# A change to a kernel

A Trainium2 kernel in raw Bass. Each change is traced through the code before it is run; then its result is given, and at the end why.

## The inputs

From the reference program:

~~~python
kernel_name = 'mk_conv_preact_d1_conv_nchw128_r4_0f927a'
~~~

The reference program's inputs, by name, type and shape:

~~~text
x: float32 [2, 32, 64, 64]
L0_conv_e0b0c1: float32 [32, 32, 3, 3]
L0_conv_e0b0c2: float32 [32, 32, 3, 3]
L0_conv_e0b1c1: float32 [32, 32, 3, 3]
L0_conv_e0b1c2: float32 [32, 32, 3, 3]
L0_conv_e1b0c1: float32 [32, 32, 3, 3]
L0_conv_e1b0c2: float32 [32, 32, 3, 3]
L0_conv_e1b0ds: float32 [32, 32, 1, 1]
L0_conv_e1b1c1: float32 [32, 32, 3, 3]
L0_conv_e1b1c2: float32 [32, 32, 3, 3]
L0_conv_e2b0c1: float32 [32, 32, 3, 3]
L0_conv_e2b0c2: float32 [32, 32, 3, 3]
L0_conv_e2b0ds: float32 [32, 32, 1, 1]
L0_conv_e2b1c1: float32 [32, 32, 3, 3]
L0_conv_e2b1c2: float32 [32, 32, 3, 3]
L0_conv_dec0w: float32 [32, 32, 2, 2]
L0_conv_dec1w: float32 [32, 32, 2, 2]
~~~

## The kernel

This version passes the check below. Parts that the changes do not touch are left out, as marked.

~~~python
from contextlib import ExitStack
from concourse import mybir
F32 = mybir.dt.float32
F32R = mybir.dt.float32r
BF16 = mybir.dt.bfloat16
ACT = mybir.ActivationFunctionType
ALU = mybir.AluOpType
IMAGES, CH, SIDE = 2, 32, 64
P = 4 * CH
BLOCKS = [SIDE // 2, SIDE // 4, SIDE // 8]
FRONT = [2, 2, 1]
EVEN_ROWS = [f + b + 1 for f, b in zip(FRONT, BLOCKS)]
EVEN_COLS = [38, 22, 12]
ODD_ROWS = [b + 1 for b in BLOCKS]
ODD_COLS = [b + 2 for b in BLOCKS]
BN_SCALE = float(1.0 / (1.0 + 0.001) ** 0.5)
GN_EPS = 1e-5
BANK = 512
BANKS = 8
STATS = 6
STATS_ROWS = [(0, 10), (10, 12), (22, 10)]
VALUES = STATS * len(STATS_ROWS)
NORM_ROWS = [(0, 12), (12, 20)]
WARM_UP = [18, 11]
FILL = 2
LEAD = 1
LAST_ORDER = [(0, 0), (1, 0), (2, 0), (0, 1), (1, 1), (3, 0), (2, 1), (3, 1), (4, 0), (5, 0), (6, 0), (4, 1), (5, 1),
              (7, 0), (6, 1), (7, 1)]
RAW_SLOTS = 4
RELU_SLOTS = 4
WEIGHTS = [
# ... lines 32 to 38 left out
STAGE_NAMES = [w[0] for w in WEIGHTS if not w[0].endswith("ds")]
STAGE = {name: s for s, name in enumerate(STAGE_NAMES)}
W_INDEX = {name: k for k, (name, _, _) in enumerate(WEIGHTS)}
WHOLE = [(1, 1), (1, 2), (2, 1), (2, 2), (0, 0)]
SIDES = [(0, 0, 2 * CH, 2 * CH, (0, 1)), (0, 2 * CH, 2 * CH, 2 * CH, (0, 2)),
         (1, 0, CH, CH, (1, 0)), (1, CH, 3 * CH, CH, (1, 0)),
         (1, 2 * CH, CH, CH, (2, 0)), (1, 3 * CH, 3 * CH, CH, (2, 0))]
SIDES_BY_ACT = {(1, 0): 2, (1, 1): 2, (2, 0): 3, (2, 1): 2}
class Stage:
    def __init__(self, name, kind, level, rows, residual=None, shortcut=None):
        self.name, self.kind, self.level, self.rows = name, kind, level, rows
        self.residual, self.shortcut = residual, shortcut
        self.together = level == 2 or kind in ("dec0", "dec1")
        self.direct = level > 0
        self.from_bank = self.direct and kind == "even"
        if kind in ("dec0", "dec1"):
            self.total = 2 if kind == "dec0" else 8
            return
        self.total = ODD_ROWS[level] if kind in ("odd", "down") else BLOCKS[level]
STAGES = [
    Stage("e0b0c1", "odd", 0, 11),
    Stage("e0b0c2", "even", 0, 16, residual="normed"),
    Stage("e0b1c1", "odd", 0, 11),
    Stage("e0b1c2", "even", 0, 16, residual="block0"),
    Stage("e1b0c1", "down", 1, 17),
    Stage("e1b0c2", "even", 1, 16, shortcut="e1b0ds"),
    Stage("e1b1c1", "odd", 1, 17),
    Stage("e1b1c2", "even", 1, 16, shortcut="identity"),
    Stage("e2b0c1", "down", 2, 9),
    Stage("e2b0c2", "even", 2, 8, shortcut="e2b0ds"),
    Stage("e2b1c1", "odd", 2, 9),
    Stage("e2b1c2", "even", 2, 8, shortcut="identity"),
    Stage("dec0w", "dec0", 1, 1),
    Stage("dec1w", "dec1", 0, 1),
]
SPLIT_ROWS = 2 * ODD_ROWS[1] + 1
SPLIT_COLS = 20
RELU_WIDTH = STAGES[0].rows * ODD_COLS[0]
class Piece:
    def __init__(self, stage, index, images, row, rows):
        self.stage, self.index, self.images, self.row, self.rows = stage, index, images, row, rows
def cut_pieces():
    pieces = []
    for s, stage in enumerate(STAGES):
        for images in [range(IMAGES)] if stage.together else [range(i, i + 1) for i in range(IMAGES)]:
            for row in range(0, stage.total, stage.rows):
                pieces.append(Piece(s, len(pieces), images, row, min(stage.rows, stage.total - row)))
    return pieces
PIECES = cut_pieces()
def last_piece(stage, images, last_row):
    return max(p.index for p in PIECES if p.stage == stage and p.images[0] <= images[-1]
               and images[0] <= p.images[-1] and p.row <= last_row)
def last_row_read(piece):
    stage = STAGES[piece.stage]
    end = piece.row + piece.rows - 1
    if stage.kind == "odd":
        return min(end, BLOCKS[stage.level] - 1)
    if stage.kind == "down":
        return min(2 * end, BLOCKS[stage.level - 1] - 1)
    if stage.kind == "even":
        return end + 1
    return BLOCKS[2] - 1 if stage.kind == "dec0" else piece.row // 4
def build(nc, x, consts, weights, out):
    ctx = ExitStack()
    with ctx:
        def sb(name, shape, dt=F32):
            return ctx.enter_context(nc.sbuf_tensor(name, shape, dt))
        def sem(name):
            return ctx.enter_context(nc.semaphore(name))
# ... lines 108 to 114 left out
        even2 = sb("even2", [P, 2, IMAGES, EVEN_ROWS[2], EVEN_COLS[2]], F32R)
        odd0 = sb("odd0", [P, 2, IMAGES, ODD_ROWS[0], ODD_COLS[0]], F32R)
        odd2 = sb("odd2", [P, 2, IMAGES, ODD_ROWS[2], ODD_COLS[2]], F32R)
        corner2 = sb("corner2", [P, 2, IMAGES, BLOCKS[2], BLOCKS[2]], F32R)
        split0 = sb("split0", [P, 2, IMAGES, 2, SPLIT_ROWS, SPLIT_COLS], F32R)
        even0_size = 2 * IMAGES * EVEN_ROWS[0] * EVEN_COLS[0]
        odd1_size, corner1_size = 2 * IMAGES * ODD_ROWS[1] * ODD_COLS[1], 2 * IMAGES * BLOCKS[1] ** 2
        shared = sb("shared", [P, max(even0_size, 3 * odd1_size + corner1_size)], F32R)
        even0 = shared[:, 0:even0_size].rearrange("p (h i r c) -> p h i r c", h=2, i=IMAGES, r=EVEN_ROWS[0])
        sides_1 = shared[:, 0:2 * odd1_size].rearrange("p (s h i r c) -> p s h i r c", s=2, h=2, i=IMAGES,
                                                       r=ODD_ROWS[1])
        odd1 = shared[:, 2 * odd1_size:3 * odd1_size].rearrange("p (h i r c) -> p h i r c", h=2, i=IMAGES,
                                                                r=ODD_ROWS[1])
        corner1 = shared[:, 3 * odd1_size:3 * odd1_size + corner1_size].rearrange(
            "p (h i r c) -> p h i r c", h=2, i=IMAGES, r=BLOCKS[1])
        even = [even0, even1[:], even2[:]]
        odd = [odd0[:], odd1, odd2[:]]
        corner = [corner1, corner2[:]]
        sides_flat = shared[:, 0:8 * ODD_ROWS[2] * ODD_COLS[2]]
        sides = [None, sides_1, sides_flat.rearrange("p (s h i r c) -> p s h i r c", s=2, h=2, i=IMAGES,
                                                     r=ODD_ROWS[2])]
        up = shared[:, 3 * odd1_size:3 * odd1_size + corner1_size].rearrange("p (h q n) -> p h q n", h=2, q=2)
        inside = [sb(f"inside{v}", [P, IMAGES if v == 2 else 1, ODD_ROWS[v], ODD_COLS[v]]) for v in range(3)]
        zeros = sb("zeros", [P, BANK // 2], BF16)
        relu = sb("relu", [P, RELU_SLOTS, RELU_WIDTH])
        raw = sb("raw", [P, RAW_SLOTS, max(m for _, m, _ in WEIGHTS), P])
        w_sb = [sb(f"w_{n}", [P, 2, m, P], F32R) for n, m, _ in WEIGHTS]
        same_channel = sb("same_channel", [P, P + 4])
        quad_mask = same_channel[:, P:P + 4]
        eye_r = sb("eye_r", [P, P], F32R)
        stats = sb("stats", [P, IMAGES, VALUES])
        moments = sb("moments", [P, IMAGES, 2])
        eps4 = sb("eps4", [P, 2])
        scratch = sb("scratch", [P, IMAGES, 8])
        psum = ctx.enter_context(nc.psum_tensor("psum", [P, BANKS, BANK], F32))
        const_loaded = sem("const_loaded")
        eye_loaded = sem("eye_loaded")
        x_loaded = [[sem(f"x_loaded{i}_{h}") for h in range(len(STATS_ROWS))] for i in range(IMAGES)]
        w_loaded = [sem(f"w_loaded_{n}") for n, _, _ in WEIGHTS]
        zeros_set = sem("zeros_set")
        eye_ready = sem("eye_ready")
# ... lines 156 to 170 left out
        w_lo = sem("w_lo")
        summed = sem("summed")
        relu_ready = sem("relu_ready")
        hi_ready = sem("hi_ready")
        lo_ready = sem("lo_ready")
        lo_kept = sem("lo_kept")
        hi_direct = sem("hi_direct")
        lo_direct = sem("lo_direct")
        up_lo_second = sem("up_lo_second")
        sides_by_act = sem("sides_by_act")
        sides_by_dve = sem("sides_by_dve")
        corner_ready = sem("corner_ready")
        skip1_ready = sem("skip1_ready")
        skip0_scaled = sem("skip0_scaled")
        skip0_added = sem("skip0_added")
        skip0_ready = sem("skip0_ready")
        result_ready = sem("result_ready")
        stored = sem("stored")
        def wait_w_lo(engine, k):
            if k == 0:
                engine.wait_ge(w_lo_first, 2)
            else:
                engine.wait_ge(w_lo, k)
        def even_inside(level, half, images, row, rows):
            f, b = FRONT[level], BLOCKS[level]
            at = even[level][:, half, images[0]:images[-1] + 1, f + row:f + row + rows, f:f + b]
            return at if len(images) > 1 else at[:, 0]
        def split_inside(half, image, row, rows):
            at = split0[:, half, image, :, row + 2:row + 2 + rows, 1:1 + BLOCKS[1]]
            return at.rearrange("p b r c -> p r c b")
        def made_by(piece, half):
            stage = STAGES[piece.stage]
            if piece is DEC0[1] and half:
                return up_lo_second
            if stage.direct:
                return lo_direct if half else hi_direct
            if half == 0:
                return hi_ready
            return lo_ready if stage.residual is None else lo_kept
        def wait_half(engine, index, half):
            signal = made_by(PIECES[index], half)
            engine.wait_ge(signal, sum(made_by(p, half) is signal for p in PIECES[:index + 1]))
        def wait_relu(engine, index):
            if STAGES[PIECES[index].stage].from_bank:
                wait_half(engine, index, 1)
            else:
                engine.wait_ge(relu_ready, sum(not STAGES[p.stage].from_bank for p in PIECES[:index + 1]))
        def bank_of(piece):
            return psum[:, piece.index % BANKS, :]
        def blocks_in(flat, piece):
            stage = STAGES[piece.stage]
            cols = ODD_COLS[stage.level] if stage.kind in ("odd", "down") else BLOCKS[stage.level]
            count = len(piece.images)
            if count == 1:
                return flat[:, 0:piece.rows * cols].rearrange("p (r c) -> p r c", c=cols)
            return flat[:, 0:count * piece.rows * cols].rearrange("p (i r c) -> p i r c", i=count, c=cols)
        def fp32_of(piece):
            if STAGES[piece.stage].kind == "dec0":
                return relu[:, piece.index % RELU_SLOTS, 0:256]
            if STAGES[piece.stage].residual is not None:
                return block0[:, piece.images[0], piece.row:piece.row + piece.rows, :]
            return blocks_in(relu[:, piece.index % RELU_SLOTS, :], piece)
        def split_of(piece, half):
            stage = STAGES[piece.stage]
            if stage.kind == "dec0":
                return up[:, half, piece.row]
            if stage.kind in ("odd", "down"):
                at = odd[stage.level][:, half, piece.images[0]:piece.images[-1] + 1,
                                      piece.row:piece.row + piece.rows, :]
                return at if len(piece.images) > 1 else at[:, 0]
            if stage.name == "e0b1c2":
                return split_inside(half, piece.images[0], piece.row, piece.rows)
            return even_inside(stage.level, half, piece.images, piece.row, piece.rows)
        def up_lo(engine, piece, signal):
            wait_relu(engine, piece.index)
            wait_half(engine, piece.index, 0)
            engine.tensor_tensor(split_of(piece, 1), fp32_of(piece), split_of(piece, 0).bitcast(F32),
                                 ALU.subtract).then_inc(signal, 1)
        def side_copy(level, image, copy):
            side, to, start, count, (sy, sx) = copy
            f = FRONT[level - 1] - 2
            if level == 1:
                source = split0[start:start + count, :, image, sx % 2, sy:sy + 2 * ODD_ROWS[1] - 1:2,
                                sx // 2:sx // 2 + ODD_COLS[1]]
            else:
                source = even[level - 1][start:start + count, :, image, f + sy:f + sy + 2 * ODD_ROWS[level] - 1:2,
                                         f + sx:f + sx + 2 * ODD_COLS[level] - 1:2]
            return sides[level][to:to + count, side, :, image], source.bitcast(F32)
        def source_of_level(level, image):
            return last_piece(STAGE["e0b1c2" if level == 1 else "e1b1c2"], [image], BLOCKS[level - 1] - 1)
        LEVEL0 = [p for p in PIECES if STAGES[p.stage].level == 0 and STAGES[p.stage].kind != "dec1"]
        LAST = [p for p in PIECES if STAGES[p.stage].kind == "dec1"]
        DEC0 = [p for p in PIECES if STAGES[p.stage].kind == "dec0"]
        spare = result[:].rearrange("p n c -> p (n c)")
        scaled = spare[:, 0:4 * P].rearrange("p (m c) -> p m c", m=4)
        eye = spare[:, 4 * P:5 * P]
        spread = spare[:, 5 * P:5 * P + IMAGES * 4 * VALUES].rearrange("p (i q s) -> p i q s", i=IMAGES, q=4)
        block = ctx.enter_context(nc.Block())
        @block.sync
        def _(sp):
            def load_x(image):
                for n, (row, rows) in enumerate(STATS_ROWS):
                    sp.dma_start(x_sb[:, image, row:row + rows, :],
                                 x[:, image, row:row + rows, :]).then_inc(x_loaded[image][n], 16)
            load_x(0)
            sp.dma_start(same_channel[:], consts[:, 0:P + 4]).then_inc(const_loaded, 16)
            for k, (name, products, _) in enumerate(WEIGHTS):
                if k >= RAW_SLOTS:
                    wait_w_lo(sp, k - RAW_SLOTS)
# ... lines 280 to 285 left out
            for first, count in stores:
                sp.wait_ge(result_ready, first + count)
                sp.dma_start(out[:, first:first + count], result[:, first:first + count]).then_inc(stored, 16)
            sp.wait_ge(stored, 16 * len(stores))
        @block.gpsimd
        def _(pool):
            for v in range(3):
# ... lines 293 to 295 left out
                pool.memset(maps[:, :, f + b:, :], 0.0)
                pool.memset(maps[:, :, f:f + b, 0:f], 0.0)
                pool.memset(maps[:, :, f:f + b, f + b:], 0.0).then_inc(zeros_set, 1)
            planes = split0[:].bitcast(F32).rearrange("p h i b r c -> p (h i b) r c")
            pool.memset(planes[:, :, 0:2, :], 0.0)
            pool.memset(planes[:, :, 2 + BLOCKS[0]:, :], 0.0)
            pool.memset(planes[:, :, 2:2 + BLOCKS[0], 0:1], 0.0)
            pool.memset(planes[:, :, 2:2 + BLOCKS[0], 1 + BLOCKS[1]:], 0.0).then_inc(zeros_set, 1)
            pool.wait_ge(w_scaled, 1)
            pool.wait_ge(w_hi, 1)
            for half in range(2):
                at = slice(2 * half, 2 * half + 2)
                pool.tensor_tensor(w_sb[0][:, 1, at], scaled[:, at], w_sb[0][:, 0, at].bitcast(F32),
                                   ALU.subtract).then_inc(w_lo_first, 1)
            for image in range(IMAGES):
                row, rows = NORM_ROWS[1]
                pool.wait_ge(norm_ready, (image + 1) * len(NORM_ROWS))
                pool.wait_ge(norm_hi, image + 1)
                pool.tensor_tensor(even_inside(0, 1, [image], row, rows), normed[:, image, row:row + rows, :],
                                   even_inside(0, 0, [image], row, rows).bitcast(F32),
                                   ALU.subtract).then_inc(norm_lo, 1)
            for piece in LEVEL0:
                if STAGES[piece.stage].residual is None:
                    wait_half(pool, piece.index, 0)
                    pool.tensor_tensor(split_of(piece, 1), fp32_of(piece), split_of(piece, 0).bitcast(F32),
                                       ALU.subtract).then_inc(lo_ready, 1)
            for image in range(IMAGES):
                pool.wait_ge(skip0_scaled, image + 1)
                pool.tensor_tensor(normed[:, image], normed[:, image], x_sb[:, image], ALU.add).then_inc(skip0_added, 1)
            wait_half(pool, source_of_level(2, IMAGES - 1), 1)
            for q in range(4):
                i, j = q // 2, q % 2
                hi, lo = [even_inside(1, half, range(IMAGES), 0, BLOCKS[1])[:, :, i::2, j::2].bitcast(F32)
                          for half in range(2)]
                last = pool.tensor_tensor(skip1[:, i, :, j], hi, lo, ALU.add)
            last.then_inc(skip1_ready, 1)
            up_lo(pool, DEC0[1], up_lo_second)
        @block.scalar
        def _(act):
            def weights_hi(k):
                _, products, scale = WEIGHTS[k]
                act.wait_ge(w_loaded[k], 16)
                act.activation(w_sb[k][:, 0], raw[:, k % RAW_SLOTS, 0:products, :], ACT.Copy,
                               scale=scale).then_inc(w_hi, 1)
            def gather_corners(level, image, quadrants=range(4)):
                f, b = FRONT[level - 1], BLOCKS[level - 1]
                for q in quadrants:
                    i, j = q // 2, q % 2
                    if level == 1:
                        source = split0[0:CH, :, image, j, 2 + i:2 + b:2, 1:1 + BLOCKS[1]]
                    else:
                        source = even[level - 1][0:CH, :, image, f + i:f + b:2, f + j:f + b:2]
                    target = corner[level - 1][CH * q:CH * q + CH, :, image]
                    last = act.activation(target, source.bitcast(F32), ACT.Copy)
                if quadrants[-1] == 3:
                    last.then_inc(corner_ready, 1)
            def gather_sides(level, image):
                wait_half(act, source_of_level(level, image), 1)
                for copy in SIDES[:SIDES_BY_ACT[level, image]]:
                    target, source = side_copy(level, image, copy)
                    last = act.activation(target, source, ACT.Copy)
                last.then_inc(sides_by_act, 1)
            act.wait_ge(ground_set, 1)
            act.activation(scratch[:, 0, 7:8], eps4[:, 0:1], ACT.Sqrt)
            weights_hi(0)
            for image in range(IMAGES):
                act.wait_ge(moments_ready, image + 1)
                act.activation(scratch[:, image, 0:1], moments[:, image, 1:2], ACT.Sqrt,
                               bias=eps4[:, 0:1], scale=4.0).then_inc(deviation, 1)
                if image == 0:
                    act.activation(scaled, raw[:, 0, 0:4, :], ACT.Copy, scale=BN_SCALE).then_inc(w_scaled, 1)
                act.wait_ge(scale_ready, image + 1)
                if image == 0:
                    act.wait_ge(zeros_set, 3)
                row, rows = NORM_ROWS[1]
                act.activation(even_inside(0, 0, [image], row, rows), x_sb[:, image, row:row + rows, :],
                               ACT.Identity, bias=scratch[:, image, 6:7],
                               scale=scratch[:, image, 5:6]).then_inc(norm_hi, 1)
            act.wait_ge(eye_loaded, 16)
            act.activation(eye_r[:], eye, ACT.Copy).then_inc(eye_ready, 1)
            for piece in LEVEL0:
                wait_relu(act, piece.index)
                whole = fp32_of(piece)
                if STAGES[piece.stage].name == "e0b1c2":
                    whole = whole.rearrange("p r (c b) -> p r c b", b=2)
                act.activation(split_of(piece, 0), whole, ACT.Relu).then_inc(hi_ready, 1)
                if piece.index + 1 < len(WEIGHTS):
                    weights_hi(piece.index + 1)
# ... lines 384 to 390 left out
            for image in range(IMAGES):
                act.activation(normed[:, image], block0[:, image], ACT.Relu, scale=BN_SCALE).then_inc(skip0_scaled, 1)
            for image in range(IMAGES):
                gather_sides(2, image)
                gather_corners(2, image)
            for image in range(IMAGES):
                act.wait_ge(skip0_added, image + 1)
                for q in range(4):
                    for i in range(2):
# ... lines 400 to 405 left out
        def _(dve):
            steps = [0]
            def step(instruction):
                steps[0] += 1
                instruction.then_inc(norm_step, 1)
                dve.wait_ge(norm_step, steps[0])
            def weights_lo(k):
                _, products, scale = WEIGHTS[k]
                dve.wait_ge(w_hi, k + 1)
                dve.scalar_tensor_tensor(out=w_sb[k][:, 1], in0=raw[:, k % RAW_SLOTS, 0:products, :], scalar=scale,
                                         in1=w_sb[k][:, 0].bitcast(F32), op0=ALU.mult,
                                         op1=ALU.subtract).then_inc(w_lo, 1)
            def norm(image):
                for n, (row, rows) in enumerate(STATS_ROWS):
# ... lines 420 to 441 left out
                dve.tensor_scalar(even_inside(0, 0, [image], row, rows), x_sb[:, image, row:row + rows, :], mean,
                                  s[:, 5:6], ALU.subtract, ALU.mult).then_inc(norm_hi_first, 1)
                dve.tensor_scalar(s[:, 6:7], s[:, 5:6], mean, -1.0, ALU.mult, ALU.mult).then_inc(scale_ready, 1)
                for n, (row, rows) in enumerate(NORM_ROWS):
                    dve.tensor_scalar(normed[:, image, row:row + rows, :], x_sb[:, image, row:row + rows, :], mean,
                                      s[:, 5:6], ALU.subtract, ALU.mult).then_inc(norm_ready, 1)
                    if n == 0:
                        dve.wait_ge(norm_ready, image * len(NORM_ROWS) + 1)
                        dve.wait_ge(norm_hi_first, image + 1)
                        dve.tensor_tensor(even_inside(0, 1, [image], row, rows), normed[:, image, row:row + rows, :],
                                          even_inside(0, 0, [image], row, rows).bitcast(F32),
                                          ALU.subtract).then_inc(norm_lo_first, 1)
            dve.memset(zeros[:], 0.0)
            dve.memset(eps4[:], 4.0 * GN_EPS).then_inc(ground_set, 1)
# ... lines 456 to 474 left out
            for piece in PIECES[:DEC0[0].index]:
                stage = STAGES[piece.stage]
                image, rows = piece.images[0], slice(piece.row, piece.row + piece.rows)
                dve.wait_ge(summed, piece.index + 1)
                sums = blocks_in(bank_of(piece), piece)
                if stage.residual is None and not stage.from_bank and piece.index >= RELU_SLOTS:
                    before = PIECES[piece.index - RELU_SLOTS]
                    wait_half(dve, before.index, 1)
                if stage.kind in ("odd", "down"):
                    mask = inside[stage.level][:] if len(piece.images) > 1 else inside[stage.level][:, 0, rows, :]
                for target, signal in ([(split_of(piece, 0), hi_direct)] if stage.direct else []) + \
                        ([] if stage.from_bank else [(fp32_of(piece), relu_ready)]):
                    if stage.kind in ("odd", "down"):
                        last = dve.scalar_tensor_tensor(out=target, in0=sums, scalar=0.0, in1=mask,
                                                        op0=ALU.max, op1=ALU.mult)
                    elif stage.residual == "normed":
                        last = dve.tensor_tensor(target, normed[:, image, rows, :], sums, ALU.add)
                    elif stage.residual == "block0":
                        last = dve.scalar_tensor_tensor(out=target, in0=block0[:, image, rows, :], scalar=0.0,
                                                        in1=sums, op0=ALU.max, op1=ALU.add)
                    else:
                        last = dve.tensor_scalar(target, sums, 0.0, None, ALU.max)
                    last.then_inc(signal, 1)
                if 0 < piece.index < len(WEIGHTS):
                    weights_lo(piece.index)
                if stage.direct:
                    if not stage.from_bank:
                        wait_relu(dve, piece.index)
                    wait_half(dve, piece.index, 0)
                    lo, hi = split_of(piece, 1), split_of(piece, 0).bitcast(F32)
                    if stage.from_bank:
                        for one in range(len(piece.images)) if len(piece.images) > 1 else [slice(None)]:
                            last = dve.scalar_tensor_tensor(out=lo[:, one], in0=sums[:, one], scalar=0.0,
                                                            in1=hi[:, one], op0=ALU.max, op1=ALU.subtract)
                        last.then_inc(lo_direct, 1)
                    else:
                        dve.tensor_tensor(lo, fp32_of(piece), hi, ALU.subtract).then_inc(lo_direct, 1)
                elif stage.residual is not None:
                    wait_half(dve, piece.index, 0)
                    if stage.name == "e0b1c2":
                        for parity in range(2):
                            last = dve.scalar_tensor_tensor(
                                out=split_of(piece, 1)[:, :, :, parity], in0=fp32_of(piece)[:, :, parity::2],
                                scalar=0.0, in1=split_of(piece, 0)[:, :, :, parity].bitcast(F32), op0=ALU.max,
                                op1=ALU.subtract)
                        last.then_inc(lo_kept, 1)
                    else:
                        dve.scalar_tensor_tensor(out=split_of(piece, 1), in0=fp32_of(piece), scalar=0.0,
                                                 in1=split_of(piece, 0).bitcast(F32), op0=ALU.max,
                                                 op1=ALU.subtract).then_inc(lo_kept, 1)
                if piece.index in (source_of_level(level, image) for level in (1, 2)):
                    wait_half(dve, piece.index, 1)
                    for copy in SIDES[SIDES_BY_ACT[stage.level + 1, image]:]:
                        last = dve.tensor_copy(*side_copy(stage.level + 1, image, copy))
                    last.then_inc(sides_by_dve, 1)
            for piece in DEC0:
                dve.wait_ge(summed, piece.index + 1)
                dve.wait_ge(skip1_ready, 1)
                wait_half(dve, piece.index - RELU_SLOTS, 1)
                for target, signal in [(split_of(piece, 0), hi_direct), (fp32_of(piece), relu_ready)]:
                    dve.scalar_tensor_tensor(out=target, in0=bank_of(piece)[:, 0:256], scalar=0.0,
                                             in1=skip1[:, piece.row].rearrange("p i j a b -> p (i j a b)"),
                                             op0=ALU.max, op1=ALU.add).then_inc(signal, 1)
                if piece.row == 0:
                    up_lo(dve, piece, lo_direct)
            dve.wait_ge(skip0_ready, IMAGES)
            for piece in LAST:
                dve.wait_ge(summed, piece.index + 1)
                dve.scalar_tensor_tensor(out=result[:, piece.row], in0=bank_of(piece)[:, 0:256], scalar=0.0,
                                         in1=skip0[:, piece.row].rearrange("p i j a b -> p (i j a b)"),
                                         op0=ALU.max, op1=ALU.add).then_inc(result_ready, 1)
        @block.tensor
        def _(pe):
            def products(target, terms, first=True, final=True):
                for n, (w, moving) in enumerate(terms):
                    last = pe.matmul(target, w, moving, start=(first and n == 0),
                                     stop=(final and n == len(terms) - 1))
                return last
            def wait_source(piece, half):
                last = last_row_read(piece)
                if piece.stage == 0:
                    second = last >= NORM_ROWS[1][0]
                    pe.wait_ge(norm_lo_first if half else norm_hi_first, piece.images[0] + 1)
                    if second:
                        pe.wait_ge(norm_lo if half else norm_hi, piece.images[0] + 1)
                else:
                    wait_half(pe, last_piece(piece.stage - 1, piece.images, last), half)
            def sum_stats(image):
                pe.wait_ge(stats_spread, image + 1)
                pe.matmul(psum[:, BANKS - 1, 0:4 * VALUES], same_channel[:, 0:P],
                          spread[:, image].rearrange("p q s -> p (q s)"),
                          start=True, stop=True).then_inc(stats_summed, 1)
            def warm_up(count, bank=BANKS - 2):
                for _ in range(count):
                    pe.matmul(psum[:, bank, 0:256], zeros[:, 0:P], zeros[:, 0:256], start=True, stop=True)
            pe.wait_ge(ground_set, 1)
            warm_up(WARM_UP[0])
            sum_stats(0)
            warm_up(WARM_UP[1])
            pe.wait_ge(zeros_set, 3)
            for piece in PIECES[:DEC0[0].index]:
                stage = STAGES[piece.stage]
                k = W_INDEX[stage.name]
                w = w_sb[k]
                images, level = piece.images, stage.level
                at = slice(images[0], images[-1] + 1)
                if piece.index >= BANKS:
                    wait_relu(pe, piece.index - BANKS)
                if piece.stage == STAGE["e1b0c1"]:
                    pe.wait_ge(zeros_set, 4)
                target = blocks_in(bank_of(piece), piece)
                terms = []
                if stage.shortcut == "identity":
                    if piece.row == 0 and level == 1:
                        pe.wait_ge(eye_ready, 1)
                    terms = [(eye_r[:], even_inside(level, half, images, piece.row, piece.rows)) for half in range(2)]
                elif stage.shortcut is not None:
                    wait_w_lo(pe, W_INDEX[stage.shortcut])
                    pe.wait_ge(corner_ready, (level - 1) * IMAGES + images[-1] + 1)
                    ds = w_sb[W_INDEX[stage.shortcut]]
                    hi, lo = [corner[level - 1][:, half, at] for half in range(2)]
                    if len(images) == 1:
                        hi, lo = hi[:, 0], lo[:, 0]
                    terms = [(ds[:, 0, 0], hi), (ds[:, 1, 0], hi), (ds[:, 0, 0], lo)]
                started = len(terms) > 0
                if started:
                    products(target, terms, final=False)
                if stage.kind == "even":
                    source, origin, stride, shifts, cols = odd[level], 0, 1, 2, BLOCKS[level]
                elif stage.kind == "odd":
                    source, origin, stride, shifts, cols = even[level], FRONT[level] - 1, 1, 2, ODD_COLS[level]
                else:
                    source, origin, stride, shifts, cols = even[level - 1], FRONT[level - 1] - 2, 2, 3, ODD_COLS[level]
                def moving(half, s):
                    if stage.name == "e1b0c1":
                        sy, sx = s // shifts, s % shifts
                        return split0[:, half, images[0], sx % 2, sy:sy + 2 * ODD_ROWS[1] - 1:2,
                                      sx // 2:sx // 2 + ODD_COLS[1]]
                    r = origin + stride * piece.row + s // shifts
                    c = origin + s % shifts
                    blocks = source[:, half, at, r:r + stride * (piece.rows - 1) + 1:stride,
                                    c:c + stride * (cols - 1) + 1:stride]
                    return blocks if len(images) > 1 else blocks[:, 0]
                pe.wait_ge(w_hi, k + 1)
                if level == 2:
                    wait_relu(pe, piece.index + 1 - BANKS)
                    warm_up(FILL, (piece.index + 1) % BANKS)
                if stage.kind == "down":
                    wait_source(piece, 0)
                    wait_w_lo(pe, k)
                    whole = [[moving(half, shifts * sy + sx) for sy, sx in WHOLE] for half in range(2)]
                    products(target, [(w[:, part, n], m) for part in range(2) for n, m in enumerate(whole[0])],
                             final=False)
                    wait_source(piece, 1)
                    products(target, [(w[:, 0, n], m) for n, m in enumerate(whole[1])], first=False, final=False)
                    pe.wait_ge(sides_by_act, (level - 1) * IMAGES + images[-1] + 1)
                    pe.wait_ge(sides_by_dve, (level - 1) * IMAGES + images[-1] + 1)
                    terms = []
                    for side in range(2):
                        hi, lo = [sides[level][:, side, half, at] for half in range(2)]
                        if len(images) == 1:
                            hi, lo = hi[:, 0], lo[:, 0]
                        n = len(WHOLE) + side
                        terms += [(w[:, 0, n], hi), (w[:, 1, n], hi), (w[:, 0, n], lo)]
                    products(target, terms, first=False).then_inc(summed, 1)
                    continue
                wait_source(piece, 0)
# ... lines 642 to 655 left out
                products(target, [(w[:, 0, s], moving(1, s)) for s in range(shifts ** 2)],
                         first=False).then_inc(summed, 1)
            w = w_sb[W_INDEX["dec0w"]]
            hi, lo = [even_inside(2, half, range(IMAGES), 0, BLOCKS[2]) for half in range(2)]
            groups = [(piece, j) for piece in DEC0 for j in range(2)]
            def dec0_target(piece, j):
                return bank_of(piece)[:, 0:256].rearrange("p (i j a b) -> p i j a b", i=IMAGES, j=2, a=8)[:, :, j]
# ... lines 663 to 666 left out
            for n in range(len(groups) + LEAD):
# ... lines 668 to 676 left out
                if n >= LEAD:
# ... lines 678 to 682 left out
                    if j == 1:
                        last.then_inc(summed, 1)
            w = w_sb[W_INDEX["dec1w"]]
            wait_w_lo(pe, W_INDEX["dec1w"])
            wait_relu(pe, LAST[0].index - BANKS)
            warm_up(FILL, LAST[0].index % BANKS)
            for n, half in LAST_ORDER:
# ... lines 690 to 695 left out
                else:
                    products(bank_of(piece)[:, 0:256], [(w[:, 0, q], source)], first=False).then_inc(summed, 1)
def blocks_of(image_map):
    n, c, h, w = image_map.shape
    return image_map.reshape(n, c, h // 2, 2, w // 2, 2).transpose(3, 5, 1, 0, 2, 4).reshape(4 * c, n, h // 2, w // 2)
def conv_blocks(w, stride):
    import numpy as np
    shifts = stride + 1
    packed = np.zeros((2, 2, w.shape[1], shifts, shifts, 2, 2, w.shape[0]), w.dtype)
    for i, s, o in np.ndindex(2, shifts, 2):
        dy = 2 * s + i - stride * o - (stride - 1)
        for j, t, p in np.ndindex(2, shifts, 2):
            dx = 2 * t + j - stride * p - (stride - 1)
            if 0 <= dy < 3 and 0 <= dx < 3:
                packed[i, j, :, s, t, o, p, :] = w[:, :, dy, dx].T
    return packed.reshape(4 * w.shape[1], shifts * shifts, 4 * w.shape[0])
def pack_sides(packed):
    import numpy as np
    whole = [packed[:, 3 * sy + sx] for sy, sx in WHOLE]
    pairs = np.zeros((P, 2, P), packed.dtype)
    for side, to, start, count, (sy, sx) in SIDES:
        pairs[to:to + count, side] = packed[start:start + count, 3 * sy + sx]
    return np.concatenate([np.stack(whole, 1), pairs], 1)
def shortcut_blocks(w):
    import numpy as np
    packed = np.zeros((4, w.shape[1], 1, 4, w.shape[0]), w.dtype)
    for q in range(4):
        packed[q, :, 0, q, :] = w[:, :, 0, 0].T
    return packed.reshape(4 * w.shape[1], 1, 4 * w.shape[0])
def deconv_blocks(w):
    import numpy as np
    packed = np.zeros((4, w.shape[0], 4, 4 * w.shape[1]), w.dtype)
    for q in range(4):
        packed[q, :, q, :] = w.transpose(0, 2, 3, 1).reshape(w.shape[0], -1)
    return packed.reshape(4 * w.shape[0], 4, 4 * w.shape[1])
def kernel(**inputs):
# ... lines 732 to 741 left out
    for name, _, _ in WEIGHTS:
# ... lines 743 to 753 left out
    ap = {n: nc.dram_tensor(n, a.shape, F32, kind="ExternalInput").ap() for n, a in arrays.items()}
    out = nc.dram_tensor("out", (P, 8, IMAGES * 2 * 64), F32, kind="ExternalOutput").ap()
# ... lines 756 to 760 left out
~~~

## The check

Each version is built for the chip and then run in the instruction-level simulator with its race detector on. The run must end, and the outputs must be finite and agree with the reference within bounds. A version can fail by a data race, a semaphore race, a deadlock, NaN or inf, wrong values, a read of memory that it has not written, or a refusal by the build. The simulator fills memory that was never written with NaN and refuses most reads of bytes that still belong to an earlier tile.

## Change 1, to the kernel above

~~~diff
--- before.py
+++ after.py
@@ -73,6 +73,8 @@
 ]
 SPLIT_ROWS = 2 * ODD_ROWS[1] + 1
 SPLIT_COLS = 20
+SPLIT1_ROWS = 2 * ODD_ROWS[2] + 1
+SPLIT1_COLS = 12
 RELU_WIDTH = STAGES[0].rows * ODD_COLS[0]
 class Piece:
     def __init__(self, stage, index, images, row, rows):
@@ -138,7 +140,11 @@
         zeros = sb("zeros", [P, BANK // 2], BF16)
         relu = sb("relu", [P, RELU_SLOTS, RELU_WIDTH])
         raw = sb("raw", [P, RAW_SLOTS, max(m for _, m, _ in WEIGHTS), P])
-        w_sb = [sb(f"w_{n}", [P, 2, m, P], F32R) for n, m, _ in WEIGHTS]
+        w_first = sb("w_first", [P, 2 * 2 * 4 * P], F32R)
+        w_sb = [w_first[:, 1024 * k:1024 * k + 1024].rearrange("p (h m c) -> p h m c", h=2, m=4) for k in range(2)]
+        w_sb += [sb(f"w_{n}", [P, 2, m, P], F32R) for n, m, _ in WEIGHTS[2:]]
+        split1 = w_first[:, 0:8 * SPLIT1_ROWS * SPLIT1_COLS].rearrange("p (h b i r c) -> p h b i r c", h=2, b=2,
+                                                                       i=IMAGES, r=SPLIT1_ROWS)
         same_channel = sb("same_channel", [P, P + 4])
         quad_mask = same_channel[:, P:P + 4]
         eye_r = sb("eye_r", [P, P], F32R)
@@ -181,6 +187,7 @@
         sides_by_dve = sem("sides_by_dve")
         corner_ready = sem("corner_ready")
         skip1_ready = sem("skip1_ready")
+        split1_zeroed = sem("split1_zeroed")
         skip0_scaled = sem("skip0_scaled")
         skip0_added = sem("skip0_added")
         skip0_ready = sem("skip0_ready")
@@ -238,6 +245,8 @@
                 at = odd[stage.level][:, half, piece.images[0]:piece.images[-1] + 1,
                                       piece.row:piece.row + piece.rows, :]
                 return at if len(piece.images) > 1 else at[:, 0]
+            if stage.name == "e1b1c2":
+                return split1[:, half, :, piece.images[0], 2:2 + BLOCKS[1], 1:1 + BLOCKS[2]]
             if stage.name == "e0b1c2":
                 return split_inside(half, piece.images[0], piece.row, piece.rows)
             return even_inside(stage.level, half, piece.images, piece.row, piece.rows)
@@ -248,13 +257,12 @@
                                  ALU.subtract).then_inc(signal, 1)
         def side_copy(level, image, copy):
             side, to, start, count, (sy, sx) = copy
-            f = FRONT[level - 1] - 2
             if level == 1:
                 source = split0[start:start + count, :, image, sx % 2, sy:sy + 2 * ODD_ROWS[1] - 1:2,
                                 sx // 2:sx // 2 + ODD_COLS[1]]
             else:
-                source = even[level - 1][start:start + count, :, image, f + sy:f + sy + 2 * ODD_ROWS[level] - 1:2,
-                                         f + sx:f + sx + 2 * ODD_COLS[level] - 1:2]
+                source = split1[start:start + count, :, sx % 2, image, sy:sy + 2 * ODD_ROWS[2] - 1:2,
+                                sx // 2:sx // 2 + ODD_COLS[2]]
             return sides[level][to:to + count, side, :, image], source.bitcast(F32)
         def source_of_level(level, image):
             return last_piece(STAGE["e0b1c2" if level == 1 else "e1b1c2"], [image], BLOCKS[level - 1] - 1)
@@ -319,13 +327,19 @@
                     wait_half(pool, piece.index, 0)
                     pool.tensor_tensor(split_of(piece, 1), fp32_of(piece), split_of(piece, 0).bitcast(F32),
                                        ALU.subtract).then_inc(lo_ready, 1)
+            pool.wait_ge(summed, last_piece(STAGE["e0b0c2"], range(IMAGES), BLOCKS[0] - 1) + 1)
+            planes = split1.bitcast(F32).rearrange("p h b i r c -> p (h b i) r c")
+            pool.memset(planes[:, :, 0:2, :], 0.0)
+            pool.memset(planes[:, :, 2 + BLOCKS[1]:, :], 0.0)
+            pool.memset(planes[:, :, 2:2 + BLOCKS[1], 0:1], 0.0)
+            pool.memset(planes[:, :, 2:2 + BLOCKS[1], 1 + BLOCKS[2]:], 0.0).then_inc(split1_zeroed, 1)
             for image in range(IMAGES):
                 pool.wait_ge(skip0_scaled, image + 1)
                 pool.tensor_tensor(normed[:, image], normed[:, image], x_sb[:, image], ALU.add).then_inc(skip0_added, 1)
             wait_half(pool, source_of_level(2, IMAGES - 1), 1)
             for q in range(4):
                 i, j = q // 2, q % 2
-                hi, lo = [even_inside(1, half, range(IMAGES), 0, BLOCKS[1])[:, :, i::2, j::2].bitcast(F32)
+                hi, lo = [split1[:, half, j, :, 2 + i:2 + BLOCKS[1]:2, 1:1 + BLOCKS[2]].bitcast(F32)
                           for half in range(2)]
                 last = pool.tensor_tensor(skip1[:, i, :, j], hi, lo, ALU.add)
             last.then_inc(skip1_ready, 1)
@@ -338,13 +352,13 @@
                 act.activation(w_sb[k][:, 0], raw[:, k % RAW_SLOTS, 0:products, :], ACT.Copy,
                                scale=scale).then_inc(w_hi, 1)
             def gather_corners(level, image, quadrants=range(4)):
-                f, b = FRONT[level - 1], BLOCKS[level - 1]
+                b = BLOCKS[level - 1]
                 for q in quadrants:
                     i, j = q // 2, q % 2
                     if level == 1:
                         source = split0[0:CH, :, image, j, 2 + i:2 + b:2, 1:1 + BLOCKS[1]]
                     else:
-                        source = even[level - 1][0:CH, :, image, f + i:f + b:2, f + j:f + b:2]
+                        source = split1[0:CH, :, j, image, 2 + i:2 + b:2, 1:1 + BLOCKS[2]]
                     target = corner[level - 1][CH * q:CH * q + CH, :, image]
                     last = act.activation(target, source.bitcast(F32), ACT.Copy)
                 if quadrants[-1] == 3:
@@ -492,6 +506,8 @@
                     elif stage.residual == "block0":
                         last = dve.scalar_tensor_tensor(out=target, in0=block0[:, image, rows, :], scalar=0.0,
                                                         in1=sums, op0=ALU.max, op1=ALU.add)
+                    elif stage.name == "e1b1c2":
+                        last = dve.tensor_scalar(target, sums.rearrange("p r (c b) -> p b r c", b=2), 0.0, None, ALU.max)
                     else:
                         last = dve.tensor_scalar(target, sums, 0.0, None, ALU.max)
                     last.then_inc(signal, 1)
@@ -502,7 +518,12 @@
                         wait_relu(dve, piece.index)
                     wait_half(dve, piece.index, 0)
                     lo, hi = split_of(piece, 1), split_of(piece, 0).bitcast(F32)
-                    if stage.from_bank:
+                    if stage.name == "e1b1c2":
+                        for parity in range(2):
+                            last = dve.scalar_tensor_tensor(out=lo[:, parity], in0=sums[:, :, parity::2], scalar=0.0,
+                                                            in1=hi[:, parity], op0=ALU.max, op1=ALU.subtract)
+                        last.then_inc(lo_direct, 1)
+                    elif stage.from_bank:
                         for one in range(len(piece.images)) if len(piece.images) > 1 else [slice(None)]:
                             last = dve.scalar_tensor_tensor(out=lo[:, one], in0=sums[:, one], scalar=0.0,
                                                             in1=hi[:, one], op0=ALU.max, op1=ALU.subtract)
@@ -580,6 +601,8 @@
                 at = slice(images[0], images[-1] + 1)
                 if piece.index >= BANKS:
                     wait_relu(pe, piece.index - BANKS)
+                if piece.stage == STAGE["e2b0c1"]:
+                    pe.wait_ge(split1_zeroed, 1)
                 if piece.stage == STAGE["e1b0c1"]:
                     pe.wait_ge(zeros_set, 4)
                 target = blocks_in(bank_of(piece), piece)
@@ -604,8 +627,12 @@
                 elif stage.kind == "odd":
                     source, origin, stride, shifts, cols = even[level], FRONT[level] - 1, 1, 2, ODD_COLS[level]
                 else:
-                    source, origin, stride, shifts, cols = even[level - 1], FRONT[level - 1] - 2, 2, 3, ODD_COLS[level]
+                    source, origin, stride, shifts, cols = None, 0, 2, 3, ODD_COLS[level]
                 def moving(half, s):
+                    if stage.name == "e2b0c1":
+                        sy, sx = s // shifts, s % shifts
+                        return split1[:, half, sx % 2, :, sy:sy + 2 * ODD_ROWS[2] - 1:2,
+                                      sx // 2:sx // 2 + ODD_COLS[2]]
                     if stage.name == "e1b0c1":
                         sy, sx = s // shifts, s % shifts
                         return split0[:, half, images[0], sx % 2, sy:sy + 2 * ODD_ROWS[1] - 1:2,
~~~

### Trace

1. The hunks in order.
 - Constants: `SPLIT1_ROWS` = 2*9+1 = 19 and `SPLIT1_COLS` = 12.
 - Buffers: `w_first` [P, 2048] F32R now backs `w_sb[0]` and `w_sb[1]`; `split1` is a view over its first 8*19*12 = 1824 elements.
 - Semaphore: a new `split1_zeroed`.
 - `split_of`: the output of `e1b1c2` moves from `even1` to `split1`.
 - `side_copy`: level 2 reads `split1`.
 - Pool: a wait on `summed`, four memsets of the `split1` border, and `skip1` read from `split1`.
 - Scalar: level-2 corners read `split1`.
 - Vector: parity-split hi and lo writes for `e1b1c2`.
 - Tensor: `e2b0c1` waits on `split1_zeroed`, and `moving` reads `split1`.

2. Size and indices. 1824 ≤ 2048, so the view fits, and the two weights held 2*4*128 = 1024 elements each before, so space does not grow. Old column `sx + 2c`, with data from 2, becomes parity `sx % 2`, index `sx//2 + c`, with data from 1. The largest index is 1+9 = 10 < 12. Rows `sy:sy+17:2` with `sy` = 2 end at 18, the last of 19. The mapping holds. The table `WEIGHTS` is left out; `scaled` shows m=4 for weight 0, and four shifts of an even stage agree for weight 1.

3. Operand shapes. Hi: the target `split1[:, half, :, image, 2:18, 1:9]` is [P,2,16,8], and `sums.rearrange("p r (c b) -> p b r c", b=2)` of [P,16,16] is [P,2,16,8]. Lo: `sums[:, :, parity::2]` is [P,16,8] against `lo[:, parity]`, also [P,16,8]. Moving operand: [P,2,9,10], matching the two-image bank view of 180 columns. `skip1`: each `hi` is [P,2,8,8], as before. Pool touches only SBUF here. Partition slices in the side and corner copies are unchanged, and partitions still come from dim 0.

4. Can the memsets overwrite weights still in use? The pieces of `e0b0c1` have 33 rows by 11, so three per image and indices 0..5. Those of `e0b0c2` are 6..9. The added wait is therefore `summed` ≥ 10. Each piece's last matmul increments `summed`, and the Trainium skill's tensor engine page states that matmuls start and complete in program order. Weights 0 and 1 serve only those two stages, and the products of those stages consume hi and lo after their waits (part of that loop is left out). `weights_lo(1)` runs at vector piece 1, long before. This overwrite is ordered.

5. Can vector interior writes of `e1b1c2` meet those weights, or the memsets? They follow `dve.wait_ge(summed, piece.index + 1)`, with indices far above 9, so the old readers are done. The interior is rows 2..17, columns 1..8; the memsets cover rows 0..1, row 18, column 0 and columns 9..11. The regions are disjoint, so no order is needed between these writers.

6. Can the added waits stall? Pool needs ten sums, which precede its own last `lo_ready` (piece 15 of `e0b1c1`). Tensor then waits for `split1_zeroed` only at `e2b0c1`. Pool does not depend on anything after that point before it increments. No cycle appears, and `split1_zeroed` has one increment and one wait.

7. Who reads the zeroed border? There are three groups.
 - Tensor, in `e2b0c1`: closed by `pe.wait_ge(split1_zeroed, 1)`.
 - Vector side copies, after `e1b1c2`.
 - Scalar side copies, in `gather_sides(2, image)`.
 
 Corners and `skip1` read rows from 2 and columns 1..8 only, so they stay inside.

8. Do vector side copies touch the border? For image 0, `SIDES[3:]` starts with `(1, 32, 96, 32, (1, 0))`: rows 1,3,...,17 of parity 0, columns 0..9. Row 1, column 0 and column 9 are border, written by Pool. The only waits on the way are `dve.wait_ge(summed, ...)` and `wait_half(dve, piece.index, 1)`, the latter on vector's own `lo_direct`. The border write's only signal is `split1_zeroed`, which vector never awaits.

9. Could an indirect chain order it? A chain needs a Pool increment issued after the memsets.
 - `split1_zeroed` is awaited by tensor at `e2b0c1`, after the `e1b1c2` matmuls whose `summed` vector consumes for image 0 and image 1. It comes too late for both copies.
 - `skip0_added` is awaited by scalar only after the level-2 gathers.
 - `skip1_ready` itself waits for `e1b1c2`, and vector awaits it at `DEC0`.
 - `up_lo_second` is later still.
 
 All `lo_ready` increments come before the memsets on Pool, so waiting on them proves nothing about the later stores. The chain is absent.

10. Same question for scalar. `gather_sides(2, 0)` waits on `lo_direct` of the `e1b1c2` source, then copies `SIDES[:3]`. The first, `(0, 1)`, reads row 0 and column 0 of parity 1: border bytes. Scalar increments `skip0_scaled` before this but receives nothing from Pool's new memsets. Lines 384 to 390 are left out, but the diff adds no `split1_zeroed` wait there; a wait on `skip0_added` there would precede the `skip0_scaled` that Pool needs and block.

11. How does level 1 differ? The `split0` memsets come early on Pool, ahead of all `lo_ready` increments, and vector waits on `lo_ready` through the ReLU slot reuse, so a later Pool signal reaches the readers. The `split1` memsets sit after the last `lo_ready`, so that protection does not carry over.

12. Would values go wrong? In usual timing Pool is free after piece 15 and zeroes the border during `e0b1c2` or early level 1, well before the copies. The bytes otherwise hold finite old weights, so NaN is unlikely and the numbers would probably be right. The engines are nevertheless unsynchronized, as the Trainium skill's architecture page says, and no semaphore orders these accesses.

13. Weighing: layout, shapes, weight reuse and progress all hold. The one fault is Pool's border memsets against the vector and scalar side copies, unordered on every schedule. The forecast is that the race detector reports a data race on the bytes of `w_first` seen as `split1`.

Verdict before the run: it fails with a data race (chance of passing: 7 in 100).

### Result

The version failed with a data race.

~~~text
RaceCondition: Single-core race (core 0)
READ(w_first) without proper synchronization with prior op WRITE(w_first) which is Pool instruction #38, but this READ is only synchronized with Pool instructions through #37.
Prior Instruction I-152 :  PL Memset wait:S[summed]>=10 out=[dt.float32@w_first_set:[[2048, 128], [228, 8], [1, 24]]] mode=Const constant=0 
Current Instruction I-548 : DVE TensorCopy wait:S[lo_direct]>=7 out=[dt.float32r@shared_set+170600:[[5320, 32], [180, 2], [1, 90]]] in=[dt.float32@w_first_set+196620:[[2048, 32], [912, 2], [24, 9], [1, 10]]] 
  F
~~~

## Trying a fix

Step 8 found this: I-548, waiting only for `lo_direct` at 7, reads from offset 196620 = 2048*96+12, row 1 column 0 of parity 0, which Pool's memset I-152 (#38) zeroes. Steps 9 and 10 extend it to scalar. Both readers need `split1_zeroed`. The message's tail is cut.

~~~diff
--- before.py
+++ after.py
@@ -366,4 +366,6 @@
             def gather_sides(level, image):
                 wait_half(act, source_of_level(level, image), 1)
+                if level == 2:
+                    act.wait_ge(split1_zeroed, 1)
                 for copy in SIDES[:SIDES_BY_ACT[level, image]]:
                     target, source = side_copy(level, image, copy)
@@ -546,4 +548,6 @@
                 if piece.index in (source_of_level(level, image) for level in (1, 2)):
                     wait_half(dve, piece.index, 1)
+                    if stage.level == 1:
+                        dve.wait_ge(split1_zeroed, 1)
                     for copy in SIDES[SIDES_BY_ACT[stage.level + 1, image]:]:
                         last = dve.tensor_copy(*side_copy(stage.level + 1, image, copy))
~~~

The single increment of `split1_zeroed` sits on the last border memset, so both waits put all four memsets before the level-2 side copies. Pool reaches it after ten sums and its level-0 `lo_ready` work, none of which needs piece 26 or the level-2 gathers, so no cycle appears. The count stays 1 and no space is added. The remaining risk is a second fault that the early stop hid, in the later `split1` reads or the left-out lines; it looks small. Chance of passing: 90 in 100.

The patched version passed the check.

The pass confirms that the two waits remove the reported race and that progress holds in the simulator; the patched version was not run on a chip. The patch cures the fault. Each wait covers image-0 bytes that its engine reads and that, by steps 9 and 10, no other chain orders, so neither is surplus, though the scalar wait was not tested alone. The side copies give up the freedom to start before the zeroing ends. No printed reader of the border is left to mend.

## Why change 1 failed

Engines run independently and only semaphores order them, as the Trainium skill's architecture page says, so each engine that reads zeroed bytes needs a chain from a signal of the zeroing or of later work on the zeroing engine, as step 11 shows for level 1. The replaced code read a border zeroed at the start, and tensor's early `pe.wait_ge(zeros_set, 3)` carried that order to vector through `summed`. A chip is exposed too: a copy running ahead of Pool would take old weights as padding (not run).

The trace in hindsight. Steps 8 to 10 decided it, and step 8 even picked out the reported copy.

Step 8 is false in "The only waits on the way": `wait_half(dve, piece.index, 0)` on `hi_direct` stands there as well. That signal is vector's own, so the conclusion holds.

Step 4 rested on the left-out `WEIGHTS` and part of the matmul loop, and step 10 on left-out scalar lines; step 12's timing and "probably be right" are guesses.

The failing run settles the vector chain of step 9. The scalar race of step 10 was not reported; the patched version orders it with its own wait. The pass also settles the layout, weight-reuse and progress doubts of steps 2 to 6 for the simulator.

To carry over. When zeroed padding moves to a buffer cleared in mid-kernel, list every engine that reads the border and find, for each, a wait before its first read that is reached, directly or through other engines, by the clearing's signal or by the signal of a later compute instruction or drain on the clearing engine.
